# A change to a kernel

A Trainium2 kernel in Tile. Each change is traced through the code before it is run; then its result is given, and at the end why.

## The inputs

From the reference program:

~~~python
kernel_name = 'mk_sandwich_d2_jaxref_r8_d8c273'
~~~

The reference program's inputs, by name, type and shape:

~~~text
L0_attn_x: float32 [4, 1024, 128]
L0_attn_time_decay: float32 [128]
L0_attn_time_first: float32 [128]
L0_attn_time_shift: float32 [1, 1, 128]
L0_attn_Wk: float32 [128, 128]
L0_attn_Wv: float32 [128, 128]
L0_attn_Wr: float32 [128, 128]
L0_attn_Wck: float32 [512, 128]
L0_attn_Wcv: float32 [128, 512]
L0_attn_Wcr: float32 [128, 128]
L0_attn_ln1_w: float32 [128]
L0_attn_ln1_b: float32 [128]
L0_attn_ln2_w: float32 [128]
L0_attn_ln2_b: float32 [128]
L0_ffn_w_gate: float32 [16, 128]
L0_ffn_w1_e: float32 [16, 64, 128]
L0_ffn_w3_e: float32 [16, 64, 128]
L0_ffn_w2_e: float32 [16, 128, 64]
L0_ffn_w1_s: float32 [128, 128]
L0_ffn_w3_s: float32 [128, 128]
L0_ffn_w2_s: float32 [128, 128]
L1_attn_Wq: float32 [128, 128]
L1_attn_Wk: float32 [128, 128]
L1_attn_Wv: float32 [128, 128]
L1_attn_Wbeta: float32 [128, 32]
L1_attn_bbeta: float32 [32]
L1_attn_Wo: float32 [128, 128]
L1_attn_bo: float32 [128]
L1_attn_ln_gamma: float32 [128]
L1_attn_ln_beta: float32 [128]
L1_ffn_attn_norm_w: float32 [128]
L1_ffn_ffn_norm_w: float32 [128]
L1_ffn_wq: float32 [128, 128]
L1_ffn_wk: float32 [32, 128]
L1_ffn_wv: float32 [32, 128]
L1_ffn_wo: float32 [128, 128]
L1_ffn_gate_w: float32 [8, 128]
L1_ffn_expert_w: float32 [8, 128, 128]
~~~

## The kernel

This version passes the check below. Parts that the changes do not touch are left out, as marked.

~~~python
from collections import deque
from contextlib import ExitStack
import numpy as np
import concourse.bass as bass
import concourse.tile as tile
from concourse import mybir
from concourse.masks import make_causal_mask, make_identity
from concourse._compat import with_exitstack
FP = mybir.dt.float32
BF = mybir.dt.bfloat16
AF = mybir.ActivationFunctionType
ALU = mybir.AluOpType
AX = mybir.AxisListType
PSUM = bass.MemoryType.PSUM
P = 128
NB = 4
T = 1024
CH = 512
NH = T // CH
NBLK = T // P
MASKED = -1.0e30
VECS = [
    "time_first", "time_shift", "ln1_w", "ln1_b", "ln2_w", "ln2_b", "bo", "ln_gamma",
    "ln_beta", "attn_norm_w", "ffn_norm_w", "bbeta0", "bbeta1",
]
VI = {n: i for i, n in enumerate(VECS)}
def r3(ap, a):
    return ap.rearrange("p (a b) -> p a b", a=a)
@with_exitstack
def sandwich(ctx: ExitStack, tc: tile.TileContext, x, vecs, cmats, rope, wa, wb, wc, wd, out):
    nc = tc.nc
    const = ctx.enter_context(tc.tile_pool(name="const", bufs=1))
    pc = ctx.enter_context(tc.tile_pool(name="pc", bufs=2))
    dram = ctx.enter_context(tc.tile_pool(name="dram", bufs=2, space=bass.MemoryType.DRAM))
    for_ab = ExitStack()
    pb = for_ab.enter_context(tc.tile_pool(name="pb", bufs=1))
    pa = for_ab.enter_context(tc.tile_pool(name="pa", bufs=2))
    nc.scalar.preload_act_table_set("natural_log_exp_and_others")
    cm = const.tile([P, 3 * P + 64], FP, name="cm")
    nc.sync.dma_start(out=cm, in_=cmats)
    center, mean, selden = (cm[:, i * P : (i + 1) * P] for i in range(3))
    into = r3(cm[:, 3 * P :], 2)
    vt = const.tile([P, len(VECS)], FP, name="vt")
    nc.sync.dma_start(out=vt, in_=vecs)
    def vec(name):
        i = VI[name]
        return vt[:, i : i + 1]
    xT = [const.tile([P, T], FP, name=f"xT{b}") for b in range(NB)]
    means = const.tile([P, NB, NBLK], FP, name="means")
    xtok = {}
    def load_x(b, h):
        xt = pa.tile([P, 4, P], FP, tag="xtok", name="xtok")
        nc.sync.dma_start(out=xt, in_=x[b, h * CH : (h + 1) * CH, :].rearrange("(n p) c -> p n c", p=P))
        xtok[b, h] = xt
    load_x(0, 0)
    wat = pa.tile([P, 12, P], FP, name="wat", bufs=1)
    nc.sync.dma_start(out=wat, in_=wa.rearrange("p (a b) -> p a b", a=12))
    load_x(0, 1)
    wbt = pb.tile([P, 3 * 1024 + 3 * 128 + 16], FP, name="wbt")
    nc.sync.dma_start(out=wbt, in_=wb)
    wct = pc.tile([P, 4 * P + 32], FP, name="wct", bufs=1)
    nc.sync.dma_start(out=wct, in_=wc)
    ident = const.tile([P, P], FP, name="ident")
    make_identity(nc, ident)
    def filled(val, name):
        t = const.tile([P, 1], FP, name=name)
        nc.gpsimd.memset(t, val)
        return t
    one = filled(1.0, "one")
    eps5 = filled(1e-5, "eps5")
    eps6 = filled(1e-6, "eps6")
    eps10 = filled(1e-10, "eps10")
    eps11 = filled(1e-11, "eps11")
    class Room:
        def __init__(self, pool, stage, bufs, sbuf=None):
            self.pool, self.stage, self.bufs, self.sbuf = pool, stage, bufs, sbuf
        def __call__(self, shape, name, dt=FP):
            return self.pool.tile(shape, dt, tag="mm" + self.stage, name=name, bufs=self.bufs)
        def scratch(self, tag, shape=(P, CH), bufs=2):
            return self.sbuf.tile(list(shape), FP, tag=tag, name=tag, bufs=bufs)
    def chunk(h):
        return slice(h * CH, (h + 1) * CH)
    def rstd(pp, var, eps, n=CH, tag="rs", scale=1.0):
        r = pp.scratch(tag, (P, n))
        nc.scalar.activation(r, var, AF.Ln, bias=eps, scale=scale)
        nc.scalar.activation(r, r, AF.Exp, scale=-0.5)
        return r
    def mean_square(pp, src, bias=0.0):
        sq = pp.scratch("sq", bufs=1)
        nc.scalar.activation(sq, src, AF.Square, bias=bias)
        return project(pp, mean, sq, "ln_v")
    def layernorm(pp, src, dst, w=None, bias=None, add_to=None):
        pc_ = project(pp, center, src, "ln_c")
        rs = rstd(pp, mean_square(pp, pc_), eps5)
        if add_to is not None:
            nc.vector.tensor_mul(rs, pc_, rs)
            nc.gpsimd.tensor_add(dst, add_to, rs)
        else:
            nc.vector.scalar_tensor_tensor(rs, pc_, w, rs, op0=ALU.mult, op1=ALU.mult)
            nc.vector.tensor_scalar_add(dst, rs, bias)
    def sigmoid(dst, src, plus=0.0):
        nc.vector.tensor_scalar(dst, src, plus, -41.0, ALU.add, ALU.max)
        nc.scalar.activation(dst, dst, AF.Exp, scale=-1.0)
        nc.scalar.activation(dst, dst, AF.Ln, bias=one)
        nc.scalar.activation(dst, dst, AF.Exp, scale=-1.0)
    def project(pp, lhsT, rhs, name):
        ps = pp([P, CH], name)
        nc.tensor.matmul(ps, lhsT=lhsT, rhs=rhs, start=True, stop=True)
        return ps
    def topk(vals, nb, n_e, k, restart, pool):
        v8 = pool.tile([P, nb, 8], FP, name="v8")
        for n in range(nb):
            nc.vector.max(out=v8[:, n, :], in_=vals[:, n, :])
        shape = [P, nb, n_e]
        thr = v8[:, :, k - 1 : k].to_broadcast(shape)
        sel = pool.tile(shape, FP, name="sel")
        nc.vector.tensor_tensor(sel, vals, thr, op=ALU.is_gt)
        eq = pool.tile(shape, FP, name="eq")
        nc.vector.tensor_tensor(eq, vals, thr, op=ALU.is_equal)
        left = pool.tile([P, nb, 1], FP, name="left")
        nc.vector.tensor_reduce(left, sel, AX.X, ALU.add)
        nc.vector.tensor_scalar(left, left, -1.0, float(k), ALU.mult, ALU.add)
        nth = pool.tile(shape, FP, name="nth")
        flat = "p n e -> p (n e)"
        nc.vector.tensor_tensor_scan(
            nth.rearrange(flat), restart.rearrange(flat), eq.rearrange(flat), 0.0,
            op0=ALU.mult, op1=ALU.add,
        )
        nc.vector.tensor_tensor(nth, nth, left.to_broadcast(shape), op=ALU.is_le)
        nc.vector.tensor_mul(eq, eq, nth)
        nc.vector.tensor_add(sel, sel, eq)
        return sel
    def restarts(nb, n_e, pool, name):
        t = pool.tile([P, nb, n_e], FP, name=name, bufs=1)
        nc.gpsimd.memset(t, 1.0)
        nc.gpsimd.memset(t[:, :, 0:1], 0.0)
        return t
    def normalized(w, nb, n_e, plus, pool):
        s = pool.tile([P, nb, 1], FP, name="wsum")
        nc.vector.tensor_reduce(s, w, AX.X, ALU.add)
        if plus:
            nc.vector.tensor_scalar_add(s, s, plus)
        nc.vector.reciprocal(s, s)
        nc.vector.tensor_mul(w, w, s.to_broadcast([P, nb, n_e]))
    nfirst = const.tile([P, 1], FP, name="nfirst")
    nc.gpsimd.tensor_scalar_mul(nfirst, vec("time_first"), -1.0)
    def stage_a(b, pp):
        ts = vec("time_shift")
        x1 = pa.tile([P, T], FP, tag="x1", name="x1")
        h2 = pa.tile([P, T + 1], FP, tag="h2", name="h2", bufs=1)
        carry = pa.tile([P, 4], FP, tag="carry", name="carry")
        nc.gpsimd.tensor_copy(carry[:, 0:1], ts)
        nc.gpsimd.memset(carry[:, 1:2], 0.0)
        nc.gpsimd.memset(carry[:, 2:3], 1.0)
        nc.gpsimd.memset(carry[:, 3:4], 0.0)
        def chained(tag, which, bufs=1):
            t = pa.tile([P, CH + 1], FP, tag=tag, name=tag, bufs=bufs)
            nc.gpsimd.tensor_copy(t[:, 0:1], carry[:, which : which + 1])
            return t
        def keep(t, which, h):
            if h + 1 < NH:
                nc.gpsimd.tensor_copy(carry[:, which : which + 1], t[:, CH : CH + 1])
        for h in range(NH):
            c = chunk(h)
            if (b, h) not in xtok:
                load_x(b, h)
            xt = xtok[b, h]
            at = means[:, b, h * 4 : h * 4 + 4]
            nc.vector.tensor_reduce(at, xt, AX.X, ALU.add)
            nc.vector.tensor_scalar_mul(at, at, 1.0 / P)
            nc.gpsimd.tensor_sub(xt, xt, at.unsqueeze(2).to_broadcast([P, 4, P]))
            pt = pp([P, CH], "x_t")
            for j in range(4):
                nc.tensor.transpose(pt[:, j * P : (j + 1) * P], xt[:, j, :], ident)
            nc.scalar.copy(xT[b][:, c], pt)
            var = mean_square(pp, xT[b][:, c])
            rs = rstd(pp, var, eps5)
            nc.gpsimd.tensor_mul(x1[:, c], xT[b][:, c], rs)
            both = rstd(pp, var, eps10, scale=1.0 + 1e-5)
            hs = chained("hs", 0, bufs=2)
            nc.vector.scalar_tensor_tensor(both, xT[b][:, c], vec("ln1_w"), both, op0=ALU.mult, op1=ALU.mult)
            nc.vector.tensor_scalar_add(hs[:, 1:], both, vec("ln1_b"))
            keep(hs, 0, h)
            xxx = pa.tile([P, CH], FP, tag="xxx", name="xxx")
            nc.gpsimd.tensor_sub(xxx, hs[:, 1:], hs[:, :CH])
            nc.vector.scalar_tensor_tensor(xxx, xxx, ts, hs[:, 1:], op0=ALU.mult, op1=ALU.add)
            k = pa.tile([P, CH], FP, tag="k", name="k")
            v = pa.tile([P, CH], FP, tag="v", name="v")
            r = pa.tile([P, CH], FP, tag="r", name="r", bufs=1)
            nc.scalar.copy(k, project(pp, wat[:, 0, :], xxx, "k_ps"))
            nc.vector.tensor_copy(v, project(pp, wat[:, 1, :], xxx, "v_ps"))
            sigmoid(r, project(pp, wat[:, 2, :], xxx, "r_ps"))
            mx = chained("mx", 1)
            nc.vector.tensor_tensor_scan(mx[:, 1:], k, k, mx[:, 0:1], op0=ALU.max, op1=ALU.max)
            keep(mx, 1, h)
            d = pa.tile([P, CH], FP, tag="d", name="d", bufs=1)
            nc.gpsimd.tensor_sub(d, mx[:, :CH], mx[:, 1:])
            nc.scalar.activation(d, d, AF.Exp)
            ss = chained("ss", 2)
            nc.gpsimd.tensor_sub(ss[:, 1:], k, mx[:, 1:])
            nc.scalar.activation(ss[:, 1:], ss[:, 1:], AF.Exp)
            nc.vector.tensor_tensor_scan(ss[:, 1:], d, ss[:, 1:], ss[:, 0:1], op0=ALU.mult, op1=ALU.add)
            keep(ss, 2, h)
            nc.scalar.activation(d, ss[:, :CH], AF.Ln)
            nc.vector.tensor_add(d, d, mx[:, :CH])
            nc.vector.tensor_sub(d, d, k)
            e1, e2 = mx[:, :CH], k
            nc.vector.tensor_scalar_min(e1, d, 0.0)
            nc.scalar.activation(e1, e1, AF.Exp)
            nc.vector.tensor_scalar_max(e2, d, 0.0)
            nc.scalar.activation(e2, e2, AF.Exp, scale=-1.0)
            nc.vector.tensor_mul(e2, e2, v)
            aa = chained("aa", 3)
            nc.vector.tensor_tensor_scan(aa[:, 1:], e1, e2, aa[:, 0:1], op0=ALU.mult, op1=ALU.add)
            keep(aa, 3, h)
            sigmoid(d, d, nfirst)
            o = xxx
            nc.gpsimd.tensor_sub(o, aa[:, :CH], v)
            nc.vector.tensor_mul(o, o, d)
            nc.gpsimd.tensor_add(o, o, v)
            nc.vector.tensor_mul(o, o, r)
            nc.gpsimd.tensor_add(x1[:, c], x1[:, c], o)
            layernorm(pp, x1[:, c], h2[:, 1 + h * CH : 1 + (h + 1) * CH], vec("ln2_w"), vec("ln2_b"))
        nc.gpsimd.tensor_copy(h2[:, 0:1], h2[:, T : T + 1])
        for h in range(NH):
            c = chunk(h)
            now = h2[:, 1 + h * CH : 1 + (h + 1) * CH]
            xx2 = pa.tile([P, CH], FP, tag="xxx", name="xx2")
            nc.gpsimd.tensor_sub(xx2, h2[:, c], now)
            nc.vector.scalar_tensor_tensor(xx2, xx2, ts, now, op0=ALU.mult, op1=ALU.add)
            kcs = []
            for j in range(4):
                kc = pa.tile([P, CH], FP, tag="kc", name="kc", bufs=4)
                nc.scalar.activation(kc, project(pp, wat[:, 3 + j, :], xx2, "kc_ps"), AF.Relu)
                nc.gpsimd.tensor_mul(kc, kc, kc)
                kcs.append(kc)
            rc = pa.tile([P, CH], FP, tag="rc", name="rc", bufs=1)
            sigmoid(rc, project(pp, wat[:, 11, :], xx2, "rc_ps"))
            pv = pp([P, CH], "vv_ps")
            for j in range(4):
                nc.tensor.matmul(pv, lhsT=wat[:, 7 + j, :], rhs=kcs[j], start=(j == 0), stop=(j == 3))
            nc.vector.tensor_mul(rc, pv, rc)
            nc.gpsimd.tensor_add(rc, rc, x1[:, c])
            layernorm(pp, rc, xT[b][:, c], add_to=xT[b][:, c])
    tri = pb.tile([P, 4, 4], FP, name="tri")
    nc.gpsimd.memset(tri, 0.0)
    for g in range(1, 4):
        nc.gpsimd.memset(tri[:, g, :g], 1.0)
    restart16 = restarts(NBLK, 16, pb, "restart16")
    w1 = r3(wbt[:, 0:1024], 8)
    w3 = r3(wbt[:, 1024:2048], 8)
# ... lines 252 to 254 left out
    def centered(w3d, n, pool, name):
        m = pool.tile([P, n, 1], FP, name=name, bufs=1)
        nc.vector.tensor_reduce(m, w3d, AX.X, ALU.add)
        nc.vector.tensor_scalar_mul(m, m, 1.0 / P)
        nc.gpsimd.tensor_sub(w3d, w3d, m.to_broadcast([P, n, P]))
    centered(w2, 8, pb, "w2mean")
    centered(w2s.unsqueeze(1), 1, pb, "w2smean")
    def stage_b(b, pp):
        n1 = pb.tile([P, T], FP, tag="n1", name="n1")
        for h in range(NH):
            rs = rstd(pp, mean_square(pp, xT[b][:, chunk(h)]), eps5)
            nc.gpsimd.tensor_mul(n1[:, chunk(h)], xT[b][:, chunk(h)], rs)
        pg = pp([P, NBLK, 16], "gate_ps")
        for n in range(NBLK):
            nc.tensor.matmul(pg[:, n, :], lhsT=n1[:, n * P : (n + 1) * P], rhs=wgate, start=True, stop=True)
        s = pb.tile([P, NBLK, 16], FP, name="s")
        nc.vector.tensor_scalar_max(s, pg, -87.0)
        nc.scalar.activation(s, s, AF.Exp, scale=-1.0)
        nc.vector.tensor_scalar_add(s, s, 1.0)
        nc.vector.reciprocal(s, s)
        pairs = s.rearrange("p n (a b) -> p (n a) b", b=2)
        hi = pb.tile([P, NBLK * 4, 2], FP, name="hi")
        lo = pb.tile([P, NBLK * 4, 2], FP, name="lo")
# ... lines 278 to 280 left out
        best = pb.tile([P, NBLK * 4], FP, name="best")
        nc.vector.tensor_max(best, hi[:, :, 0], hi[:, :, 1])
        second = pb.tile([P, NBLK * 4], FP, name="second")
        nc.vector.tensor_tensor(second, hi[:, :, 0], hi[:, :, 1], op=ALU.min)
        other = pb.tile([P, NBLK * 4], FP, name="other")
        nc.vector.tensor_max(other, lo[:, :, 0], lo[:, :, 1])
        nc.vector.tensor_max(second, second, other)
        nc.vector.tensor_add(best, best, second)
        shape = [P, NBLK, 4, 4]
        mine = r3(best, NBLK).unsqueeze(3).to_broadcast(shape)
        theirs = r3(best, NBLK).unsqueeze(2).to_broadcast(shape)
        gt = pb.tile(shape, FP, name="gt")
        nc.vector.tensor_tensor(gt, theirs, mine, op=ALU.is_gt)
        ge = pb.tile(shape, FP, name="ge")
        nc.vector.tensor_tensor(ge, theirs, mine, op=ALU.is_equal)
        nc.vector.tensor_mul(ge, ge, tri.unsqueeze(1).to_broadcast(shape))
        nc.vector.tensor_add(gt, gt, ge)
        allowed = pb.tile([P, NBLK, 4], FP, name="allowed")
        nc.vector.tensor_reduce(allowed, gt, AX.X, ALU.add)
        nc.vector.tensor_single_scalar(allowed, allowed, 2.0, op=ALU.is_lt)
        masked = pb.tile([P, NBLK, 16], FP, name="masked")
        m4 = masked.rearrange("p n (g e) -> p n g e", g=4)
        a4 = allowed.unsqueeze(3).to_broadcast(shape)
        nc.vector.tensor_mul(m4, s.rearrange("p n (g e) -> p n g e", g=4), a4)
        sel = topk(masked, NBLK, 16, 4, restart16, pb)
        nc.vector.tensor_mul(sel, sel, s)
        normalized(sel, NBLK, 16, 1e-6, pb)
        comb = pb.tile([16, T], FP, tag="comb", name="comb")
        rows = dram.tile([16, T], FP, tag="rows", name="rows")
        for h in range(NH):
            pt = pp([16, CH], "comb_ps")
            for j in range(4):
                nc.tensor.transpose(pt[:, j * P : (j + 1) * P], sel[:, h * 4 + j, :], ident)
            nc.scalar.copy(comb[:, chunk(h)], pt)
        nc.sync.dma_start(out=rows, in_=comb)
        pairs_of = rows.rearrange("(c e) t -> c e t", e=2)
        for h in range(NH):
            c = chunk(h)
            py = pp([P, CH], "y_ps")
            hid = []
            def add_up(last):
                w, a = hid.pop(0)
                nc.tensor.matmul(py, lhsT=w, rhs=a, start=(w is w2s), stop=last)
            for j in [8, 0, 1, 2, 3, 4, 5, 6, 7]:
                shared = j == 8
                pgate = project(pp, w1s if shared else w1[:, j, :], n1[:, c], "g_ps")
                pup = project(pp, w3s if shared else w3[:, j, :], n1[:, c], "u_ps")
                g = pb.tile([P, CH], FP, tag="g", name="g", bufs=2)
                sigmoid(g, pgate)
                nc.vector.tensor_mul(g, pgate, g)
                a = pb.tile([P, CH], FP, tag="hid", name="hid", bufs=4)
                nc.vector.tensor_mul(a, pup, g)
                if not shared:
                    gate = pb.tile([P, CH], FP, tag="gate", name="gate", bufs=4)
                    nc.sync.dma_start(out=gate, in_=pairs_of[j][:, c].unsqueeze(1).to_broadcast([2, 64, CH]))
                    nc.gpsimd.tensor_mul(a, a, gate)
                hid.append((w2s if shared else w2[:, j, :], a))
                if len(hid) > 2:
                    add_up(False)
            add_up(False)
            add_up(True)
            rs = rstd(pp, mean_square(pp, py), eps5)
            nc.vector.tensor_mul(rs, py, rs)
            nc.gpsimd.tensor_add(xT[b][:, c], xT[b][:, c], rs)
    wqk = [wct[:, i * P : (i + 1) * P] for i in range(2)]
    wv_c, wo_c = wct[:, 2 * P : 3 * P], wct[:, 3 * P : 4 * P]
    wbeta = wct[:, 4 * P :].rearrange("p (h c) -> p h c", c=2)
    wrot = pc.tile([P, 2, P], FP, name="wrot", bufs=1)
    for i in range(2):
        src = wqk[i].rearrange("p (h a d) -> p h a d", a=2, d=4)
        dst = wrot[:, i, :].rearrange("p (h a d) -> p h a d", a=2, d=4)
        nc.gpsimd.tensor_copy(dst[:, :, 0, :], src[:, :, 1, :])
        nc.gpsimd.tensor_copy(dst[:, :, 1, :], src[:, :, 0, :])
    wbrep = pc.tile([P, 2, P], FP, name="wbrep", bufs=1)
    for c in range(2):
# ... lines 356 to 358 left out
        )
    centered(wo_c.unsqueeze(1), 1, pc, "womean")
    gcenter = pc.tile([P, P], FP, name="gcenter", bufs=1)
    nc.vector.tensor_scalar_mul(gcenter, center, vec("ln_gamma"))
    less = pc.tile([P, 2], FP, name="less", bufs=1)
    with tc.tile_pool(name="pp0", bufs=1, space=PSUM) as pp0:
        for i, name in enumerate(("bo", "ln_beta")):
            ps = pp0.tile([P, 1], FP, name="less_ps", bufs=1)
            nc.tensor.matmul(ps, lhsT=center, rhs=vec(name), start=True, stop=True)
            nc.vector.tensor_copy(less[:, i : i + 1], ps)
    bo_c, beta_c = less[:, 0:1], less[:, 1:2]
    rope3 = rope.rearrange("p (a t) -> p a t", a=2)
    LAG = 8
    def wait_for_it():
        for _ in range(LAG):
            yield
    def mean_square_steps(pp, src):
        sq = pp.scratch("sq", bufs=1)
        nc.scalar.activation(sq, src, AF.Square)
        yield
        ps = project(pp, mean, sq, "ln_v")
        yield
        return ps
    def stage_c(b, pp):
        behind_c = pc.tile([P, 2, 9], FP, tag="behind_c", name="behind_c")
        for h in range(NH):
            c = chunk(h)
            n2 = pc.tile([P, CH], FP, tag="n2", name="n2", bufs=1)
            phi = [pc.tile([P, CH], FP, tag=f"phi{i}", name=f"phi{i}", bufs=1) for i in range(2)]
            beta = [pc.tile([P, CH], FP, tag=f"beta{i}", name=f"beta{i}", bufs=1) for i in range(2)]
            turn = pc.tile([P, 2, CH], FP, tag="turn", name="turn", bufs=1)
            nc.sync.dma_start(out=turn, in_=rope3[:, :, c])
            var = yield from mean_square_steps(pp, xT[b][:, c])
            rs = rstd(pp, var, eps5)
            yield
            nc.gpsimd.tensor_mul(n2, xT[b][:, c], rs)
            yield
            pv = project(pp, wv_c, n2, "v_ps")
            yield
            v = pc.tile([P, CH], FP, tag="u", name="v", bufs=1)
            nc.scalar.copy(v, pv)
            yield
            rows = dram.tile([P, CH], FP, tag="v", name="v_rows")
            nc.sync.dma_start(out=rows, in_=v)
            by_e = rows.rearrange("(h e) t -> e h t", e=8)
            for i in range(2):
                straight = project(pp, wqk[i], n2, "qk_ps")
                yield
                u = pc.tile([P, CH], FP, tag="u", name="u", bufs=1)
                w = pc.tile([P, CH], FP, tag="w", name="w", bufs=1)
                nc.vector.tensor_mul(u, straight, turn[:, 0, :])
                turned = project(pp, wrot[:, i, :], n2, "rot_ps")
                yield
                nc.vector.tensor_mul(w, turned, turn[:, 1, :])
# ... lines 413 to 430 left out
            def fetch(e):
                values[e] = pc.tile([P, CH], FP, tag="vrep", name="vrep", bufs=3)
                nc.sync.dma_start(out=values[e], in_=by_e[e].unsqueeze(1).to_broadcast([16, 8, CH]))
            def keyed(e):
                kvs[e] = pc.tile([P, CH], FP, tag="kv", name="kv")
                nc.gpsimd.tensor_mul(kvs[e], values.pop(e), k)
            def scan(e, i):
                if i == 0:
                    sts[e] = [pc.tile([P, CH], FP, tag=f"st{m}", name=f"st{m}") for m in range(2)]
                before = behind_c[:, i, e : e + 1]
                nc.vector.tensor_tensor_scan(
                    sts[e][i], beta[i], kvs[e], before if h else 0.0, op0=ALU.mult, op1=ALU.add,
                )
            def add(e):
                s0, s1 = sts.pop(e)
                if h + 1 < NH:
                    for i, st in enumerate((s0, s1)):
                        nc.scalar.copy(behind_c[:, i, e : e + 1], st[:, CH - 1 : CH])
                sums_e[e] = pc.tile([P, CH], FP, tag="qs", name="qs", bufs=5)
                nc.gpsimd.tensor_add(sums_e[e], s0, s1)
            def times_q(e):
                nc.vector.tensor_mul(sums_e[e], sums_e[e], q)
# ... lines 453 to 455 left out
            for n, e in enumerate(order + [None, None, None]):
# ... lines 457 to 471 left out
                if n == 3:
                    den = project(pp, selden, sums_e.pop(8), "den_ps")
                    yield
                    qz = pc.tile([P, CH], FP, tag="qz", name="qz", bufs=1)
                    nc.scalar.activation(qz, den, AF.Ln, bias=eps6)
                    nc.scalar.activation(qz, qz, AF.Exp, scale=-1.0)
                if n in (7, 11):
                    part = n // 8
                    pn = pp([P, CH], "num_ps")
                    for e4 in range(4):
                        nc.tensor.matmul(
                            pn[32 * e4 : 32 * e4 + 32, :], lhsT=into[:, part, :], rhs=sums_e.pop(4 * part + e4),
                            start=True, stop=True,
                        )
                    yield
                    o = pc.tile([P, CH], FP, tag="o", name="o")
# ... lines 488 to 494 left out
            hh = pc.tile([P, CH], FP, tag="u", name="hh", bufs=1)
            nc.vector.scalar_tensor_tensor(hh, po, bo_c, n2, op0=ALU.add, op1=ALU.add)
            yield
            var = yield from mean_square_steps(pp, hh)
            rs = rstd(pp, var, eps5)
            yield
            nc.gpsimd.tensor_mul(hh, hh, rs)
            yield
            pg = project(pp, gcenter, hh, "g_ps")
            yield
            ho = pc.tile([P, CH], FP, tag="w", name="ho", bufs=1)
            nc.scalar.activation(ho, pg, AF.Identity, bias=beta_c)
            yield
            var = yield from mean_square_steps(pp, ho)
            rs = rstd(pp, var, eps5)
            yield
            nc.gpsimd.tensor_mul(ho, ho, rs)
            nc.gpsimd.tensor_add(xT[b][:, c], xT[b][:, c], ho)
            yield
    def whole(steps):
        for _ in steps:
            pass
    with tc.tile_pool(name="pp1", bufs=1, space=PSUM) as psum:
        room_a, room_b, room_c = Room(psum, "a", 2, pa), Room(psum, "b", 3, pb), Room(psum, "c", 3, pc)
        stage_a(0, room_a)
        stage_a(1, room_a)
        stage_b(0, room_b)
        stage_a(2, room_a)
        stage_b(1, room_b)
        whole(stage_c(0, room_c))
        stage_a(3, room_a)
        stage_b(2, room_b)
        stage_b(3, room_b)
        whole(stage_c(1, room_c))
    for_ab.close()
    pd = ctx.enter_context(tc.tile_pool(name="pd", bufs=2))
    pk = ctx.enter_context(tc.tile_pool(name="pk", bufs=1))
    psum = ctx.enter_context(tc.tile_pool(name="pp2", bufs=2, space=PSUM))
    scores, to_max, pp, room_f = Room(psum, "s", 2), Room(psum, "m", 2), Room(psum, "d", 2), Room(psum, "c", 2, pc)
    wdt = pk.tile([P, 128 + 32 + 32 + 128 + 8 + 1024], FP, name="wdt")
    nc.sync.dma_start(out=wdt, in_=wd)
    identb = pk.tile([P, P], BF, name="identb")
    nc.gpsimd.tensor_copy(identb, ident)
    later = pk.tile([P, 4, P], BF, name="later")
    m = pk.tile([P, P], FP, name="m")
# ... lines 540 to 543 left out
    wexp = r3(wdt[:, 328:], 8)
    centered(wexp, 8, pk, "wmean")
    restart8 = restarts(4, 8, pk, "restart8")
    QSCALE = float(1.0 / np.sqrt(8).astype(np.float32))
    KROWS, ROWS = 72, 75
    keys_r = [pk.tile([P, 4, T], BF, name=f"keys_r{i}") for i in range(2)]
    for kr in keys_r:
        nc.gpsimd.memset(kr[64:128], -1.0)
    def parts3(dst, src, first):
        left = pd.tile(list(src.shape), FP, tag="left3", name="left3", bufs=1)
        nc.gpsimd.tensor_sub(left, src, first)
        nc.gpsimd.tensor_copy(dst[:, 1], left)
        nc.gpsimd.tensor_sub(dst[:, 2], left, dst[:, 1])
    n3s, qrs, vas, drams, sums, pavs = {}, {}, {}, {}, {}, {}
    held = deque()
    behind_it = deque()
    now, due = [0], []
    def later_on(ticks, fn):
        due.append((now[0] + ticks, fn))
    def heads(b, h):
        c = chunk(h)
        if h == 0:
            vas[b] = pd.tile([P, NBLK, 4, 32], FP, tag="va", name="va")
            nc.gpsimd.memset(vas[b], 0.0)
            nc.gpsimd.memset(vas[b][:, :, :, 8:9], 1.0)
            drams[b] = (
                dram.tile([3, P, T], BF, tag="dq", name="dq"), dram.tile([3, 32, T], BF, tag="dk", name="dk"),
            )
        dq, dk = drams[b]
        n3 = n3s[b, h] = pd.tile([P, CH], FP, tag="n3", name="n3", bufs=4)
        a = pd.tile([P, CH], FP, tag="a", name="a", bufs=1)
        var = yield from mean_square_steps(room_f, xT[b][:, c])
        rs = rstd(room_f, var, eps5)
        both = rstd(room_f, var, eps11, scale=1.0 + 1e-6)
# ... lines 578 to 581 left out
        for w, n, scale, to, name in (
            (wdt[:, 128:160], 32, 1.0, dk, "k"), (wdt[:, 0:128], P, QSCALE, dq, "q"),
        ):
# ... lines 585 to 587 left out
            whole_ = pd.tile([n, CH], FP, tag="whole", name=name + "w", bufs=1)
            part = pd.tile([n, 3, CH], BF, tag="part", name=name + "p", bufs=1)
# ... lines 590 to 604 left out
    def spread(b, h):
        c = chunk(h)
        dq, dk = drams[b]
        kr = keys_r[b % 2]
        qr = qrs[b, h] = pd.tile([P, 16, CH], BF, tag="qr", name="qr")
        for i in range(3):
            for j in range(3):
                rows = slice((3 * i + j) * 8, (3 * i + j + 1) * 8)
                nc.sync.dma_start(out=kr[rows, :, c], in_=dk[j].rearrange("(g d) t -> d g t", d=8)[:, :, c])
                nc.sync.dma_start(out=qr[rows, :, :], in_=dq[i].rearrange("(h d) t -> d h t", d=8)[:, :, c])
    def maxima(b, i):
# ... lines 616 to 620 left out
        ms = pd.tile([P, 2, 16], FP, tag="ms", name="ms", bufs=3)
# ... lines 622 to 635 left out
        def early(h):
            sc = to_max([P, CH], "sm")
            nc.tensor.matmul(sc, lhsT=qr[0:KROWS, h, tb], rhs=kr[0:KROWS, h // 4, 0:CH], start=True, stop=True)
            nc.vector.tensor_reduce(ms[:, 1, h : h + 1], sc, AX.X, ALU.max)
        def rows():
            mp = pd.tile([P, 3, 16], BF, tag="mp", name="mp", bufs=3)
            left = pd.tile([P, 16], FP, tag="ml", name="ml", bufs=3)
# ... lines 643 to 649 left out
            def turned():
                pm = pp([48, P], "m_ps", BF)
                nc.tensor.transpose(pm, mp.rearrange("p i h -> p (i h)"), identb)
                def kept():
                    mt = pd.tile([48, P], BF, tag="mt", name="mt", bufs=3)
                    nc.vector.tensor_copy(mt, pm)
                    for k in range(3):
                        nc.sync.dma_start(out=qr[KROWS + k : KROWS + k + 1, :, tb], in_=mt[16 * k : 16 * k + 16, :])
                later_on(1, kept)
# ... lines 659 to 663 left out
    def weighted(b, i):
        qr, kr, va = qrs[b, i // 4], keys_r[b % 2], vas[b]
        tb = slice(i % 4 * P, (i % 4 + 1) * P)
        def products():
            for _ in range(4):
                j, g, pr = held.popleft()[1:]
                if (j, g) == (0, 0):
                    pavs[b, i] = pp([P, CH], "av")
                nc.tensor.matmul(
                    pavs[b, i][32 * g : 32 * g + 32, :], lhsT=va[:, j, g, :], rhs=pr, start=(j == 0), stop=(j == i),
                )
            if j == i:
                later_on(1, finish)
        def unit(j, g):
# ... lines 678 to 682 left out
            pr = pd.tile([P, CH], FP, tag="pr", name="pr", bufs=10)
# ... lines 684 to 693 left out
        def finish():
            av = pd.tile([P, CH], FP, tag="avs", name="av_sb")
            nc.vector.tensor_copy(av, pavs.pop((b, i)))
            if i % 4 == 0:
                sums[b, i // 4] = dram.tile([4, 4, 9, CH], FP, tag="sums", name="sums")
            to = sums[b, i // 4].rearrange("g r d t -> g d r t")
            def stored():
                for g in range(4):
                    nc.sync.dma_start(out=to[g][:, :, tb], in_=r3(av[32 * g : 32 * g + 9, :], 4))
                if i % 4 == 3:
                    behind_it.append(experts(b, i // 4))
            later_on(2, stored)
        return [lambda j=j, g=g: unit(j, g) for j in range(i + 1) for g in range(4)]
    def project_out(b, h):
        n3, of = n3s[b, h], sums.pop((b, h))
        num = pd.tile([P, CH], FP, tag="num", name="num", bufs=1)
        den = pd.tile([P, CH], FP, tag="den", name="den", bufs=1)
        heads_of = of.rearrange("g r d t -> (g r) d t")
        nc.sync.dma_start(out=den, in_=heads_of[:, 8:9].to_broadcast([16, 8, CH]))
        nc.sync.dma_start(out=num, in_=heads_of[:, 0:8])
        yield from wait_for_it()
        nc.scalar.activation(den, den, AF.Ln)
        nc.scalar.activation(den, den, AF.Exp, scale=-1.0)
# ... lines 717 to 724 left out
    def experts(b, h):
        yield from wait_for_it()
        yield from project_out(b, h)
        c = chunk(h)
        hT = n3s[b, h]
        n4 = pd.tile([P, CH], FP, tag="n4", name="n4", bufs=1)
        var = yield from mean_square_steps(room_f, hT)
        rs = rstd(room_f, var, eps6)
# ... lines 733 to 739 left out
        lg = pd.tile([P, 4, 8], FP, name="lg")
# ... lines 741 to 743 left out
        top = pd.tile([P, 4, 1], FP, name="top")
# ... lines 745 to 750 left out
        pt = room_f([8, CH], "comb_ps")
# ... lines 752 to 754 left out
        comb = pd.tile([8, CH], FP, tag="last", name="comb", bufs=1)
        nc.scalar.copy(comb, pt)
        yield
        row = dram.tile([8, CH], FP, tag="row", name="row")
# ... lines 759 to 761 left out
        def spread_gate():
            every = pd.tile([P, CH], FP, tag="every", name="every", bufs=3)
            nc.sync.dma_start(out=every, in_=row[len(gates)].partition_broadcast(P))
            gates.append(every)
        for e in range(3):
            spread_gate()
        yield from wait_for_it()
        y = room_f([P, CH], "y")
        nc.tensor.matmul(y, lhsT=center, rhs=hT, start=True, stop=False)
        for e in range(8):
            share = pd.tile([P, CH], FP, tag="share", name="share")
# ... lines 773 to 780 left out
        var = yield from mean_square_steps(room_f, n4)
        rs = rstd(room_f, var, eps5)
# ... lines 783 to 790 left out
        last = pd.tile([P, 4, P], FP, tag="last", name="last", bufs=1)
# ... lines 792 to 797 left out
    AHEAD = 2
    blocks = [(b, i) for b in range(NB) for i in range(NBLK)]
    def units_of(n):
        first = weighted(*blocks[n])
        second = maxima(*blocks[n + AHEAD]) if n + AHEAD < len(blocks) else []
        done = 0
        for k, u in enumerate(first):
            yield u
            while done < len(second) and (done + 1) * len(first) <= (k + 1) * len(second):
                yield second[done]
                done += 1
        yield from second[done:]
    ready = set()
    def front():
        for b in range(1, NB):
            if b >= 2:
                yield from stage_c(b, room_f)
            for h in range(NH):
                yield from heads(b, h)
                ready.add((b, h))
    coming = front()
    PER_TICK, PER_TICK_BEHIND = 0.5, 0.67
    owed = [0.0, 0.0]
    def advance():
        if next(coming, True):
            owed[0] = -1.0e9
    def tick():
        now[0] += 1
        while due and min(due, key=lambda d: d[0])[0] <= now[0]:
# ... lines 827 to 880 left out
def _arrays(i):
# ... lines 882 to 891 left out
    }
    def rows(w):
        return w.reshape(-1, P, w.shape[1]).transpose(1, 0, 2).reshape(P, -1)
    wa = [a[L0 + "Wk"].T, a[L0 + "Wv"].T, a[L0 + "Wr"].T, a[L0 + "Wck"].T, rows(a[L0 + "Wcv"].T), a[L0 + "Wcr"].T]
# ... lines 896 to 910 left out
def kernel(**inputs):
# ... lines 912 to 915 left out
    for name, a in _arrays(inputs).items():
        a = np.ascontiguousarray(a)
        arrays[f"in_{name}_dram"] = a
        args.append(nc.dram_tensor(f"in_{name}_dram", a.shape, mybir.dt.from_np(a.dtype), kind="ExternalInput").ap())
    out = nc.dram_tensor("out_0_dram", (NB, T, P), FP, kind="ExternalOutput").ap()
# ... lines 921 to 925 left out
~~~

## The check

Each version is built for the chip and then run in the instruction-level simulator with its race detector on. The run must end, and the outputs must be finite and agree with the reference within bounds. A version can fail by a data race, a semaphore race, a deadlock, NaN or inf, wrong values, a read of memory that it has not written, or a refusal by the build. The simulator fills memory that was never written with NaN and refuses most reads of bytes that still belong to an earlier tile. Tile gives a tile its slot at its first write; tiles of one tag take their slots in the order in which the code first writes them, while other ready work may be reordered; a deadlock over slots is found when the kernel is built. The race detector takes semaphore waits and drains, with what follows from them, as order. Queue order serves between TensorE's matmuls and transposes, except in the row-tile case below; on another engine it does not order a compute instruction's write after an earlier compute instruction's read, whatever the distance. It also counts as data races, when nothing orders them, two engines on one PSUM bank and 32-partition quadrant, reads included; two matmuls from different row tiles of one tiling mode into one bank and quadrant; and two Pool instructions in which different Q7 cores both read or both write the same 16 partitions, the cores being counted from each operand's start partition. A wait on an engine's compute instruction covers its earlier compute instructions. Most reads of SBUF or PSUM bytes last written under another tensor's name are refused, padding included.

## Change 1, to the kernel above

~~~diff
--- before.py
+++ after.py
@@ -32,9 +32,9 @@
     const = ctx.enter_context(tc.tile_pool(name="const", bufs=1))
     pc = ctx.enter_context(tc.tile_pool(name="pc", bufs=2))
     dram = ctx.enter_context(tc.tile_pool(name="dram", bufs=2, space=bass.MemoryType.DRAM))
-    for_ab = ExitStack()
-    pb = for_ab.enter_context(tc.tile_pool(name="pb", bufs=1))
-    pa = for_ab.enter_context(tc.tile_pool(name="pa", bufs=2))
+    for_a, for_b = ExitStack(), ExitStack()
+    pa = for_a.enter_context(tc.tile_pool(name="pa", bufs=1, side="left"))
+    pb = for_b.enter_context(tc.tile_pool(name="pb", bufs=1, side="right"))
     nc.scalar.preload_act_table_set("natural_log_exp_and_others")
     cm = const.tile([P, 3 * P + 64], FP, name="cm")
     nc.sync.dma_start(out=cm, in_=cmats)
@@ -49,13 +49,13 @@
     means = const.tile([P, NB, NBLK], FP, name="means")
     xtok = {}
     def load_x(b, h):
-        xt = pa.tile([P, 4, P], FP, tag="xtok", name="xtok")
+        xt = pa.tile([P, 4, P], FP, tag="xtok", name="xtok", bufs=2)
         nc.sync.dma_start(out=xt, in_=x[b, h * CH : (h + 1) * CH, :].rearrange("(n p) c -> p n c", p=P))
         xtok[b, h] = xt
     load_x(0, 0)
     wat = pa.tile([P, 12, P], FP, name="wat", bufs=1)
     nc.sync.dma_start(out=wat, in_=wa.rearrange("p (a b) -> p a b", a=12))
-    load_x(0, 1)
+    load_x(1, 0)
     wbt = pb.tile([P, 3 * 1024 + 3 * 128 + 16], FP, name="wbt")
     nc.sync.dma_start(out=wbt, in_=wb)
     wct = pc.tile([P, 4 * P + 32], FP, name="wct", bufs=1)
@@ -72,12 +72,12 @@
     eps10 = filled(1e-10, "eps10")
     eps11 = filled(1e-11, "eps11")
     class Room:
-        def __init__(self, pool, stage, bufs, sbuf=None):
-            self.pool, self.stage, self.bufs, self.sbuf = pool, stage, bufs, sbuf
+        def __init__(self, pool, stage, bufs, sbuf=None, own=""):
+            self.pool, self.stage, self.bufs, self.sbuf, self.own = pool, stage, bufs, sbuf, own
         def __call__(self, shape, name, dt=FP):
             return self.pool.tile(shape, dt, tag="mm" + self.stage, name=name, bufs=self.bufs)
         def scratch(self, tag, shape=(P, CH), bufs=2):
-            return self.sbuf.tile(list(shape), FP, tag=tag, name=tag, bufs=bufs)
+            return self.sbuf.tile(list(shape), FP, tag=tag + self.own, name=tag, bufs=bufs)
     def chunk(h):
         return slice(h * CH, (h + 1) * CH)
     def rstd(pp, var, eps, n=CH, tag="rs", scale=1.0):
@@ -86,18 +86,9 @@
         nc.scalar.activation(r, r, AF.Exp, scale=-0.5)
         return r
     def mean_square(pp, src, bias=0.0):
-        sq = pp.scratch("sq", bufs=1)
+        sq = pp.scratch("rs")
         nc.scalar.activation(sq, src, AF.Square, bias=bias)
         return project(pp, mean, sq, "ln_v")
-    def layernorm(pp, src, dst, w=None, bias=None, add_to=None):
-        pc_ = project(pp, center, src, "ln_c")
-        rs = rstd(pp, mean_square(pp, pc_), eps5)
-        if add_to is not None:
-            nc.vector.tensor_mul(rs, pc_, rs)
-            nc.gpsimd.tensor_add(dst, add_to, rs)
-        else:
-            nc.vector.scalar_tensor_tensor(rs, pc_, w, rs, op0=ALU.mult, op1=ALU.mult)
-            nc.vector.tensor_scalar_add(dst, rs, bias)
     def sigmoid(dst, src, plus=0.0):
         nc.vector.tensor_scalar(dst, src, plus, -41.0, ALU.add, ALU.max)
         nc.scalar.activation(dst, dst, AF.Exp, scale=-1.0)
@@ -145,21 +136,31 @@
     nfirst = const.tile([P, 1], FP, name="nfirst")
     nc.gpsimd.tensor_scalar_mul(nfirst, vec("time_first"), -1.0)
     def stage_a(b, pp):
+        own = pp.own
         ts = vec("time_shift")
-        x1 = pa.tile([P, T], FP, tag="x1", name="x1")
-        h2 = pa.tile([P, T + 1], FP, tag="h2", name="h2", bufs=1)
-        carry = pa.tile([P, 4], FP, tag="carry", name="carry")
+        def buf(tag, shape=(P, CH), bufs=1):
+            return pa.tile(list(shape), FP, tag=tag + own, name=tag, bufs=bufs)
+        x1 = buf("x1", (P, T))
+        h2 = buf("h2", (P, T + 1))
+        carry = buf("carry", (P, 4), 2)
         nc.gpsimd.tensor_copy(carry[:, 0:1], ts)
         nc.gpsimd.memset(carry[:, 1:2], 0.0)
         nc.gpsimd.memset(carry[:, 2:3], 1.0)
         nc.gpsimd.memset(carry[:, 3:4], 0.0)
-        def chained(tag, which, bufs=1):
-            t = pa.tile([P, CH + 1], FP, tag=tag, name=tag, bufs=bufs)
+        def chained(tag, which):
+            t = buf(tag, (P, CH + 1))
             nc.gpsimd.tensor_copy(t[:, 0:1], carry[:, which : which + 1])
             return t
         def keep(t, which, h):
             if h + 1 < NH:
                 nc.gpsimd.tensor_copy(carry[:, which : which + 1], t[:, CH : CH + 1])
+        def sigmoid_steps(dst, src, plus=0.0):
+            nc.vector.tensor_scalar(dst, src, plus, -41.0, ALU.add, ALU.max)
+            yield
+            nc.scalar.activation(dst, dst, AF.Exp, scale=-1.0)
+            nc.scalar.activation(dst, dst, AF.Ln, bias=one)
+            nc.scalar.activation(dst, dst, AF.Exp, scale=-1.0)
+            yield
         for h in range(NH):
             c = chunk(h)
             if (b, h) not in xtok:
@@ -169,79 +170,116 @@
             nc.vector.tensor_reduce(at, xt, AX.X, ALU.add)
             nc.vector.tensor_scalar_mul(at, at, 1.0 / P)
             nc.gpsimd.tensor_sub(xt, xt, at.unsqueeze(2).to_broadcast([P, 4, P]))
+            yield
             pt = pp([P, CH], "x_t")
             for j in range(4):
                 nc.tensor.transpose(pt[:, j * P : (j + 1) * P], xt[:, j, :], ident)
             nc.scalar.copy(xT[b][:, c], pt)
+            yield
             var = mean_square(pp, xT[b][:, c])
+            yield
             rs = rstd(pp, var, eps5)
+            both = rstd(pp, var, eps10, scale=1.0 + 1e-5)
+            yield
             nc.gpsimd.tensor_mul(x1[:, c], xT[b][:, c], rs)
-            both = rstd(pp, var, eps10, scale=1.0 + 1e-5)
-            hs = chained("hs", 0, bufs=2)
+            hs = chained("hs", 0)
             nc.vector.scalar_tensor_tensor(both, xT[b][:, c], vec("ln1_w"), both, op0=ALU.mult, op1=ALU.mult)
             nc.vector.tensor_scalar_add(hs[:, 1:], both, vec("ln1_b"))
             keep(hs, 0, h)
-            xxx = pa.tile([P, CH], FP, tag="xxx", name="xxx")
+            yield
+            xxx = buf("xxx")
             nc.gpsimd.tensor_sub(xxx, hs[:, 1:], hs[:, :CH])
             nc.vector.scalar_tensor_tensor(xxx, xxx, ts, hs[:, 1:], op0=ALU.mult, op1=ALU.add)
-            k = pa.tile([P, CH], FP, tag="k", name="k")
-            v = pa.tile([P, CH], FP, tag="v", name="v")
-            r = pa.tile([P, CH], FP, tag="r", name="r", bufs=1)
+            yield
+            k, v, r = buf("k"), buf("v"), buf("r")
             nc.scalar.copy(k, project(pp, wat[:, 0, :], xxx, "k_ps"))
             nc.vector.tensor_copy(v, project(pp, wat[:, 1, :], xxx, "v_ps"))
-            sigmoid(r, project(pp, wat[:, 2, :], xxx, "r_ps"))
+            yield
+            later_r = sigmoid_steps(r, project(pp, wat[:, 2, :], xxx, "r_ps"))
             mx = chained("mx", 1)
             nc.vector.tensor_tensor_scan(mx[:, 1:], k, k, mx[:, 0:1], op0=ALU.max, op1=ALU.max)
             keep(mx, 1, h)
-            d = pa.tile([P, CH], FP, tag="d", name="d", bufs=1)
+            yield
+            next(later_r)
+            d = buf("d")
             nc.gpsimd.tensor_sub(d, mx[:, :CH], mx[:, 1:])
             nc.scalar.activation(d, d, AF.Exp)
             ss = chained("ss", 2)
             nc.gpsimd.tensor_sub(ss[:, 1:], k, mx[:, 1:])
             nc.scalar.activation(ss[:, 1:], ss[:, 1:], AF.Exp)
+            yield
             nc.vector.tensor_tensor_scan(ss[:, 1:], d, ss[:, 1:], ss[:, 0:1], op0=ALU.mult, op1=ALU.add)
             keep(ss, 2, h)
+            yield from later_r
             nc.scalar.activation(d, ss[:, :CH], AF.Ln)
+            yield
             nc.vector.tensor_add(d, d, mx[:, :CH])
             nc.vector.tensor_sub(d, d, k)
+            yield
             e1, e2 = mx[:, :CH], k
             nc.vector.tensor_scalar_min(e1, d, 0.0)
             nc.scalar.activation(e1, e1, AF.Exp)
             nc.vector.tensor_scalar_max(e2, d, 0.0)
             nc.scalar.activation(e2, e2, AF.Exp, scale=-1.0)
+            yield
             nc.vector.tensor_mul(e2, e2, v)
             aa = chained("aa", 3)
             nc.vector.tensor_tensor_scan(aa[:, 1:], e1, e2, aa[:, 0:1], op0=ALU.mult, op1=ALU.add)
             keep(aa, 3, h)
-            sigmoid(d, d, nfirst)
+            yield
+            yield from sigmoid_steps(d, d, nfirst)
             o = xxx
             nc.gpsimd.tensor_sub(o, aa[:, :CH], v)
             nc.vector.tensor_mul(o, o, d)
+            yield
             nc.gpsimd.tensor_add(o, o, v)
             nc.vector.tensor_mul(o, o, r)
+            yield
             nc.gpsimd.tensor_add(x1[:, c], x1[:, c], o)
-            layernorm(pp, x1[:, c], h2[:, 1 + h * CH : 1 + (h + 1) * CH], vec("ln2_w"), vec("ln2_b"))
+            yield
+            pc_ = project(pp, center, x1[:, c], "ln_c")
+            var = mean_square(pp, pc_)
+            yield
+            rs = rstd(pp, var, eps5)
+            yield
+            nc.vector.scalar_tensor_tensor(rs, pc_, vec("ln2_w"), rs, op0=ALU.mult, op1=ALU.mult)
+            nc.vector.tensor_scalar_add(h2[:, 1 + h * CH : 1 + (h + 1) * CH], rs, vec("ln2_b"))
+            yield
         nc.gpsimd.tensor_copy(h2[:, 0:1], h2[:, T : T + 1])
         for h in range(NH):
             c = chunk(h)
             now = h2[:, 1 + h * CH : 1 + (h + 1) * CH]
-            xx2 = pa.tile([P, CH], FP, tag="xxx", name="xx2")
+            xx2 = buf("xxx")
             nc.gpsimd.tensor_sub(xx2, h2[:, c], now)
             nc.vector.scalar_tensor_tensor(xx2, xx2, ts, now, op0=ALU.mult, op1=ALU.add)
+            yield
+            rc = buf("r")
+            later_r = sigmoid_steps(rc, project(pp, wat[:, 11, :], xx2, "rc_ps"))
+            next(later_r)
             kcs = []
             for j in range(4):
                 kc = pa.tile([P, CH], FP, tag="kc", name="kc", bufs=4)
                 nc.scalar.activation(kc, project(pp, wat[:, 3 + j, :], xx2, "kc_ps"), AF.Relu)
-                nc.gpsimd.tensor_mul(kc, kc, kc)
+                nc.scalar.activation(kc, kc, AF.Square)
                 kcs.append(kc)
-            rc = pa.tile([P, CH], FP, tag="rc", name="rc", bufs=1)
-            sigmoid(rc, project(pp, wat[:, 11, :], xx2, "rc_ps"))
+                if j % 2:
+                    yield
+            yield from later_r
             pv = pp([P, CH], "vv_ps")
             for j in range(4):
                 nc.tensor.matmul(pv, lhsT=wat[:, 7 + j, :], rhs=kcs[j], start=(j == 0), stop=(j == 3))
+            yield
             nc.vector.tensor_mul(rc, pv, rc)
             nc.gpsimd.tensor_add(rc, rc, x1[:, c])
-            layernorm(pp, rc, xT[b][:, c], add_to=xT[b][:, c])
+            yield
+            pc_ = project(pp, center, rc, "ln_c")
+            var = mean_square(pp, pc_)
+            yield
+            rs = rstd(pp, var, eps5)
+            yield
+            nc.vector.tensor_mul(rs, pc_, rs)
+            nc.gpsimd.tensor_add(xT[b][:, c], xT[b][:, c], rs)
+            yield
     tri = pb.tile([P, 4, 4], FP, name="tri")
     nc.gpsimd.memset(tri, 0.0)
     for g in range(1, 4):
@@ -305,14 +343,14 @@
         sel = topk(masked, NBLK, 16, 4, restart16, pb)
         nc.vector.tensor_mul(sel, sel, s)
         normalized(sel, NBLK, 16, 1e-6, pb)
-        comb = pb.tile([16, T], FP, tag="comb", name="comb")
         rows = dram.tile([16, T], FP, tag="rows", name="rows")
         for h in range(NH):
             pt = pp([16, CH], "comb_ps")
             for j in range(4):
                 nc.tensor.transpose(pt[:, j * P : (j + 1) * P], sel[:, h * 4 + j, :], ident)
-            nc.scalar.copy(comb[:, chunk(h)], pt)
-        nc.sync.dma_start(out=rows, in_=comb)
+            comb = pb.tile([16, CH], FP, tag="comb", name="comb")
+            nc.scalar.copy(comb, pt)
+            nc.sync.dma_start(out=rows[:, chunk(h)], in_=comb)
         pairs_of = rows.rearrange("(c e) t -> c e t", e=2)
         for h in range(NH):
             c = chunk(h)
@@ -325,15 +363,18 @@
                 shared = j == 8
                 pgate = project(pp, w1s if shared else w1[:, j, :], n1[:, c], "g_ps")
                 pup = project(pp, w3s if shared else w3[:, j, :], n1[:, c], "u_ps")
-                g = pb.tile([P, CH], FP, tag="g", name="g", bufs=2)
-                sigmoid(g, pgate)
-                nc.vector.tensor_mul(g, pgate, g)
                 a = pb.tile([P, CH], FP, tag="hid", name="hid", bufs=4)
-                nc.vector.tensor_mul(a, pup, g)
+                nc.vector.tensor_scalar_max(a, pgate, -41.0)
+                g = pb.tile([P, CH], FP, tag="g", name="g", bufs=3)
+                nc.scalar.activation(g, a, AF.Exp, scale=-1.0)
+                nc.scalar.activation(g, g, AF.Ln, bias=one)
+                nc.scalar.activation(g, g, AF.Exp, scale=-1.0)
+                nc.vector.tensor_mul(a, pup, a)
                 if not shared:
-                    gate = pb.tile([P, CH], FP, tag="gate", name="gate", bufs=4)
+                    gate = pb.tile([P, CH], FP, tag="gate", name="gate", bufs=3)
                     nc.sync.dma_start(out=gate, in_=pairs_of[j][:, c].unsqueeze(1).to_broadcast([2, 64, CH]))
-                    nc.gpsimd.tensor_mul(a, a, gate)
+                    nc.gpsimd.tensor_mul(g, g, gate)
+                nc.vector.tensor_mul(a, a, g)
                 hid.append((w2s if shared else w2[:, j, :], a))
                 if len(hid) > 2:
                     add_up(False)
@@ -373,7 +414,7 @@
         for _ in range(LAG):
             yield
     def mean_square_steps(pp, src):
-        sq = pp.scratch("sq", bufs=1)
+        sq = pp.scratch("rs")
         nc.scalar.activation(sq, src, AF.Square)
         yield
         ps = project(pp, mean, sq, "ln_v")
@@ -514,23 +555,32 @@
     def whole(steps):
         for _ in steps:
             pass
-    with tc.tile_pool(name="pp1", bufs=1, space=PSUM) as psum:
-        room_a, room_b, room_c = Room(psum, "a", 2, pa), Room(psum, "b", 3, pb), Room(psum, "c", 3, pc)
-        stage_a(0, room_a)
-        stage_a(1, room_a)
-        stage_b(0, room_b)
-        stage_a(2, room_a)
-        stage_b(1, room_b)
-        whole(stage_c(0, room_c))
-        stage_a(3, room_a)
-        stage_b(2, room_b)
-        stage_b(3, room_b)
-        whole(stage_c(1, room_c))
-    for_ab.close()
-    pd = ctx.enter_context(tc.tile_pool(name="pd", bufs=2))
-    pk = ctx.enter_context(tc.tile_pool(name="pk", bufs=1))
-    psum = ctx.enter_context(tc.tile_pool(name="pp2", bufs=2, space=PSUM))
-    scores, to_max, pp, room_f = Room(psum, "s", 2), Room(psum, "m", 2), Room(psum, "d", 2), Room(psum, "c", 2, pc)
+    def by_turns(*several):
+        left = list(several)
+        while left:
+            left = [g for g in left if not next(g, True)]
+    banks = ExitStack()
+    pp_a, pp_b, pp_c = (
+        banks.enter_context(tc.tile_pool(name="pp1" + n, bufs=1, space=PSUM)) for n in "abc"
+    )
+    rooms_a = [Room(pp_a, "a", 3, pa, f"_{i}") for i in range(2)]
+    room_b, room_c = Room(pp_b, "b", 3, pb), Room(pp_c, "c", 2, pc)
+    for b in range(0, NB, 2):
+        by_turns(stage_a(b, rooms_a[0]), stage_a(b + 1, rooms_a[1]))
+    stage_b(0, room_b)
+    whole(stage_c(0, room_c))
+    for b in range(1, NB):
+        stage_b(b, room_b)
+    whole(stage_c(1, room_c))
+    banks.close()
+    for_a.close()
+    for_b.close()
+    pk = ctx.enter_context(tc.tile_pool(name="pk", bufs=1, side="left", reuse_waits="tile"))
+    pd = ctx.enter_context(tc.tile_pool(name="pd", bufs=2, side="left", reuse_waits="tile"))
+    pf, pm, ps, pav = (
+        ctx.enter_context(tc.tile_pool(name="pp2" + n, bufs=2, space=PSUM, reuse_waits="tile")) for n in "fmsd"
+    )
+    room_f, to_max, scores, pp = Room(pf, "f", 2, pc), Room(pm, "m", 2), Room(ps, "s", 2), Room(pav, "d", 2)
     wdt = pk.tile([P, 128 + 32 + 32 + 128 + 8 + 1024], FP, name="wdt")
     nc.sync.dma_start(out=wdt, in_=wd)
     identb = pk.tile([P, P], BF, name="identb")
~~~

### Trace

1. The diff, hunk by hunk.
 - Pools: `pa` goes to the left side with default `bufs=1`, and `pb` to the right side, each with its own stack.
 - `xtok` gets `bufs=2`; the second early load is (1,0) instead of (0,1).
 - `Room` gains `own`, which is added to scratch tags only; the PSUM tag stays `"mm" + self.stage`.
 - `mean_square` and `mean_square_steps` take their square from tag `rs` (2 slots), and `sq` goes away; `layernorm` is inlined.
 - `stage_a` becomes a generator whose `buf` tags carry `own`; `xtok` and `kc` stay without it. `rc` takes tag `r`. The squaring of `kc` moves from Pool to ScalarE.
 - `stage_b`: `comb` is [16, 512] per half. `a` holds the clamped gate and `g` the sigmoid; `g` has 3 slots and `gate` has 3.
 - Driver: `by_turns` runs two `stage_a` generators. PSUM is a 3, b 3, c 2; later there are four pools of 2, with `reuse_waits="tile"`.

2. PSUM size. 3 + 3 + 2 = 8 banks of one [P, 512] fp32 tile each, and later 4 x 2 = 8. The Trainium skill's PSUM page gives 8 banks of 2 KiB per partition, so both phases fit exactly.

3. How do the two generators interleave? `left = [g for g in left if not next(g, True)]` advances each by one yield per round. A bare `yield` gives None, so the generator stays; an exhausted one gives True and is dropped. The only branch on `b` is `if (b, h) not in xtok: load_x(b, h)`, which holds no yield. `next(later_r)` inside the body consumes the inner first yield alike in both. So G0 (b=0) and G1 (b=1) are in lockstep: segment n of G0, then segment n of G1.

4. `xtok`, 2 slots, shared. (0,0) and (1,0) are loaded first. At h=1 G0 writes (0,1), which needs (0,0) released; its last readers are the four transposes of h=0, all earlier and needing only PSUM. G1's (1,1) follows (1,0) likewise. This closes.

5. Scratch `rs_0`, 2 slots. In the first part the order is square, `rs`, `both`. `both` needs the square released, and its reader is the `ln_v` matmul, issued earlier. The next square follows `rs`, whose reader is `tensor_mul(x1[:, c], xT[b][:, c], rs)`. No cycle arises, and G1 uses `rs_1`.

6. PSUM tag `mma`: 3 slots for both generators. Does holding `pc_` over two yields lock it? Order: G0 `pc_`, G0 `ln_v`, G1 `pc_`, G1 `ln_v`. The fourth needs one freed; G0 `ln_v` is freed by the Ln in `rstd`, which needs an `rs_0` slot. Slots at that point are the present square and an earlier `both`, whose reader (`tensor_scalar_add(hs[:, 1:], ...)`) is long past. The Ln can run, so G1 `ln_v` gets its bank. The later `r_ps` tiles are two held over one yield, with `d` chains needing no PSUM between. Both close.

7. Single-slot chains `hs`, `mx`, `ss`, `aa`. At h=1 `mx` is first written by the carry copy, after the h=0 `mx` was last read by the `aa` scan as `e1`. The `keep` of `mx` ran before `e1` overwrote columns 0..511, and it reads column 512. These are acyclic. `rc` in tag `r` waits for `tensor_mul(o, o, r)` of the first loop, which is earlier.

8. Tag `kc`: `kc = pa.tile([P, CH], FP, tag="kc", name="kc", bufs=4)` has no `own`, and `if j % 2: yield` splits the four in two pairs. Run by hand for the channel-mix loop, h=0:
 - Round R, G0: `rc_ps`, `kc_ps0`, `kc_ps1`; writes kc tiles 1 and 2 (j=0,1); yields.
 - Round R, G1: the same; writes kc tiles 3 and 4. All four slots are now taken.
 - Round R+1, G0: `kc_ps2`, `kc_ps3`; kc tiles 5 and 6 are to be written (j=2,3); yields.
 - Round R+1, G1: `kc_ps2`, `kc_ps3`; kc tiles 7 and 8; yields.
 - Round R+2: each runs `yield from later_r`, and no kc is read.
 - Round R+3, G0: `pv = pp([P, CH], "vv_ps")` and its four matmuls reading kcs[0..3]; then G1's.
 Tiles 1 to 4 have exactly three accesses: the Relu, the in-place Square and the `pv` matmul. Each is therefore held until its `pv` matmul.

9. Could tile 5 nevertheless get a slot, by the scheduler moving G0's `pv` matmul for j=0 ahead? That matmul reads only kcs[0] and `wat`, so it does not itself need tile 5. It writes `pv`, though, which needs an `mma` bank, and tiles of one tag are first written in code order. Between `kc_ps1` of G1 and `pv` of G0 stand four `mma` tiles: G0 `kc_ps2`, G0 `kc_ps3`, G1 `kc_ps2`, G1 `kc_ps3`.
 - G0 `kc_ps2` is released by the Relu that writes kc tile 5. That Relu waits for a kc slot.
 - G0 `kc_ps3` waits on kc tile 6, and G1 `kc_ps2` on kc tile 7.
 - These three fill all 3 banks. G1 `kc_ps3` gets none, and `pv` comes after it.
 So kc 5 waits for a `pv` matmul; `pv` waits for an `mma` bank behind `kc_ps3` of G1; the bank waits for the Relu of kc 5. The ring closes, and no freedom of reordering breaks it. Tile inserts waits for slots but makes no new slot.

10. Does the old form explain the count of 4? Before, one `stage_a` ran its four kc tiles and its `pv` matmuls without another's tiles between them, so 4 slots sufficed. Here the two phases demand 8 live tiles from 4 slots. `own` was put on `r`, `xxx`, `k`, `x1` and `h2`, but this tag is allocated by `pa.tile` directly. The count disagrees, and nothing releases early.

11. Remaining places. Halved `comb` with one slot: the second copy waits for the first DMA, and `rows` columns 0..511 and 512..1023 are both written before the `pairs_of` reads. In the expert loop, `py` holds one bank and `pgate`/`pup` the other two; `pgate` is last read by `tensor_scalar_max`, `pup` by `tensor_mul(a, pup, a)`, and neither depends on a later PSUM tile. `hid` has 4 slots with at most 3 pending. `tensor_mul(g, g, gate)` on Pool has SBUF operands only, which the PSUM rules allow. Parts of `stage_b` and `stage_c` are left out and are not needed for the finding.

12. Weighing. The slot ring of steps 8 and 9 is met in the first pair of `stage_a` runs, on every schedule, before any other stage is traced into trouble; all lines it rests on are printed. Forecast: the build should find instructions waiting on each other over the `kc` slots and the `mma` banks, a deadlock.

Verdict before the run: it deadlocks (chance of passing: 4 in 100).

### Result

The version deadlocked.

~~~text
DeadlockException: Deadlock detected!
Tile turn_1895 (needed by I-1896, InstDMACopy from kernel.py::431) is waiting for a slot of tag 'turn' (without tag= or offset=, a tile's tag is its name) of pool 'pc' (bufs=1); all of that tag's slots are held by turn_1678.
Tile xtok_906 (needed by I-907, InstDMACopy from kernel.py::53) is waiting for a slot of tag 'xtok' (without tag= or offset=, a tile's tag is its name) of pool 'pa' (bufs=2); all of that tag's slots are held by xtok_719, xtok_731.
Tile xxx_619 (needed by I-620, InstTensorTensor from kernel.py::253) is waiting for a slot of tag 'xxx_1' of pool 'pa' (bufs=1); all of that tag's slots are held by xxx_523.
Tile kc_554 (needed by I-557, InstActivation from kernel.py::262) is waiting for a slot of tag 'kc' (without tag= or offset=, a tile's tag is its name) of pool 'pa' (bufs=4); all of that tag's slots are held by kc_530, kc_535, kc_544, kc_549.
Tile kc_ps_570 (needed by I-571, InstMatmult from kernel.py::99) is waiting for a slot of tag 'mma' of pool 'pp1a' (bufs=3); all of that tag's slots are held by kc_ps_555, kc_ps_560, kc_ps_565.
If the tiles on a line above must be live at the same time, raise bufs= for their tag or give some of them another tag.
  line 971, in kernel: with tile.TileContext(nc) as tc:
~~~

## Trying a fix

Steps 8 and 9 found it. kc_530, kc_535, kc_544 and kc_549 are step 8's first four tiles; kc_554 is its fifth. kc_ps_555, kc_ps_560 and kc_ps_565 hold step 9's banks; kc_ps_570 waits. The repair must read four tiles before the other generator writes any.

~~~diff
--- before.py
+++ after.py
@@ -263,11 +263,9 @@
                 nc.scalar.activation(kc, kc, AF.Square)
                 kcs.append(kc)
-                if j % 2:
-                    yield
-            yield from later_r
             pv = pp([P, CH], "vv_ps")
             for j in range(4):
                 nc.tensor.matmul(pv, lhsT=wat[:, 7 + j, :], rhs=kcs[j], start=(j == 0), stop=(j == 3))
             yield
+            yield from later_r
             nc.vector.tensor_mul(rc, pv, rc)
             nc.gpsimd.tensor_add(rc, rc, x1[:, c])
~~~

Each generator now traces its four `kc` tiles and their `pv` matmuls without a yield between, so four slots suffice and no SBUF is added. The first `pv` holds one `mma` bank while the second generator's `kc_ps` tiles rotate through the other two. `rc_ps` is read before them. The risk is a later fault that this deadlock hid, above all the two-slot `rs` tag shared by `heads` and `experts`. Chance of passing: 77 in 100.

The patched version passed the check.

The pass confirms that the `kc` ring is gone and that no fault behind it, over `rs` included, fails this check; the patched version was not run on a chip. The patch cures the fault, giving up two switches per half of the channel mix. "The repair must read four tiles before the other generator writes any" is too strong as a general rule: where SBUF has room for four more [128, 512] fp32 tiles, `own` in the `kc` tag would give eight slots; in this kernel the open pools leave too little.

## Why change 1 failed

The deciding rule is Tile's: tiles of one tag are first written in code order, so a reader whose own output tile queues behind the blocked ones cannot be moved ahead. Before the change `stage_a` ran whole, with its four `kc` tiles and their `pv` matmuls together, which kept these lines safe. Dropping the `j % 2` yield alone would leave one before `pv` (not run).

On a chip. The build stops while the instructions are being ordered, so no program exists and nothing reaches a chip.

The trace in hindsight. The forecast was right. Steps 8 and 9 decided it, and both hold. Step 9 also tested whether the `pv` matmul could be moved ahead, and closed that with the order of the tag. The patched version, which differs only in this loop, passes, which agrees with what the trace closed on bank count, `rs`, `mma` over `ln_c`, and `comb`. The `comb` and expert-loop lines that step 11 rests on are printed.

To carry over. When a stage becomes a generator run in turns with another, count, for each tag the two share, the tiles live across every yield, and check that the reader that frees them needs no slot queued behind the blocked tiles.
